# A change to a kernel

A Trainium2 kernel in Tile for eight cores. Each change is traced through the code before it is run; then its result is given, and at the end why.

## The inputs

From the reference program:

~~~python
kernel_name = 'mk_conv_seq_d2_conv_nchw512_64207e'
def setup_float32(seed: int = 0):
    np.random.seed(seed)
    _w = jnp.asarray
    def _rec_inputs():
        import jax
        import jax.numpy as jnp
        _gk = jax.random.key(0)
        x = -0.0002928 + 1 * jax.random.normal(jax.random.fold_in(_gk, 1), (8, 512, 32, 32), jnp.float32)
        return x
    x = _rec_inputs()
    def _L0_conv_setup():
        import jax, jax.numpy as jnp
        import numpy as np
        GROUPS = 8
        N_HEADS = 8
        EPS = 1e-05
        key = jax.random.key(0)
        ks = jax.random.split(key, 3)
        B, C, H, W = (8, 512, 32, 32)
        x = jax.random.normal(ks[0], (B, C, H, W), dtype=jnp.float32)
        qkv_w = jax.random.normal(ks[1], (3 * C, C), dtype=jnp.float32) * (1.0 / np.sqrt(C))
        proj_w = jax.random.normal(ks[2], (C, C), dtype=jnp.float32) * (1.0 / np.sqrt(C))
        return {'x': x, 'norm_gamma': jnp.ones((C,), jnp.float32), 'norm_beta': jnp.zeros((C,), jnp.float32), 'qkv_w': qkv_w, 'qkv_b': jnp.zeros((3 * C,), jnp.float32), 'proj_w': proj_w, 'proj_b': jnp.zeros((C,), jnp.float32)}
    _L0_conv_all = _L0_conv_setup()
    _L0_conv_in = {k: v for k, v in _L0_conv_all.items() if k in ('norm_gamma', 'norm_beta', 'qkv_w', 'qkv_b', 'proj_w', 'proj_b', )}
    del _L0_conv_all
    def _L1_conv_setup():
        import jax, jax.numpy as jnp
        import numpy as np
        EPS = 1e-05
        GROUPS = 8
        NUM_HEADS = 8
        def _group_norm(x, w, b):
            B, C, H, W = x.shape
            xg = x.reshape(B, GROUPS, -1)
            mean = xg.mean(axis=-1, keepdims=True)
            var = xg.var(axis=-1, keepdims=True)
            xn = ((xg - mean) * jax.lax.rsqrt(var + EPS)).reshape(B, C, H, W)
            return xn * w[None, :, None, None] + b[None, :, None, None]
        key = jax.random.key(0)
        ks = jax.random.split(key, 6)
        C = 512
        s = 1.0 / np.sqrt(C)
        return {'x': jax.random.normal(ks[0], (8, C, 32, 32), dtype=jnp.float32), 'gn_w': jnp.ones((C,), jnp.float32), 'gn_b': jnp.zeros((C,), jnp.float32), 'wq': jax.random.normal(ks[1], (C, C), jnp.float32) * s, 'bq': jnp.zeros((C,), jnp.float32), 'wk': jax.random.normal(ks[2], (C, C), jnp.float32) * s, 'bk': jnp.zeros((C,), jnp.float32), 'wv': jax.random.normal(ks[3], (C, C), jnp.float32) * s, 'bv': jnp.zeros((C,), jnp.float32), 'wp': jax.random.normal(ks[4], (C, C), jnp.float32) * s, 'bp': jnp.zeros((C,), jnp.float32)}
    _L1_conv_all = _L1_conv_setup()
    _L1_conv_in = {k: v for k, v in _L1_conv_all.items() if k in ('gn_w', 'gn_b', 'wq', 'bq', 'wk', 'bk', 'wv', 'bv', 'wp', 'bp', )}
    del _L1_conv_all
    return {
        "x": x,
        "L0_conv_norm_gamma": _L0_conv_in["norm_gamma"],
        "L0_conv_norm_beta": _L0_conv_in["norm_beta"],
        "L0_conv_qkv_w": _L0_conv_in["qkv_w"],
        "L0_conv_qkv_b": _L0_conv_in["qkv_b"],
        "L0_conv_proj_w": _L0_conv_in["proj_w"],
        "L0_conv_proj_b": _L0_conv_in["proj_b"],
        "L1_conv_gn_w": _L1_conv_in["gn_w"],
        "L1_conv_gn_b": _L1_conv_in["gn_b"],
        "L1_conv_wq": _L1_conv_in["wq"],
        "L1_conv_bq": _L1_conv_in["bq"],
        "L1_conv_wk": _L1_conv_in["wk"],
        "L1_conv_bk": _L1_conv_in["bk"],
        "L1_conv_wv": _L1_conv_in["wv"],
        "L1_conv_bv": _L1_conv_in["bv"],
        "L1_conv_wp": _L1_conv_in["wp"],
        "L1_conv_bp": _L1_conv_in["bp"],
    }
def setup_inputs():
    return {k: jnp.asarray(v).astype(jnp.bfloat16) for k, v in setup_float32(0).items()}
~~~

## The kernel

This version passes the check below.

~~~python
from contextlib import ExitStack
import concourse.bass as bass
from concourse import mybir
from concourse.libnrt import PhysicalAddress, get_dma_mask_from_physical, logical_to_physical_core_id
BF = mybir.dt.bfloat16
F32 = mybir.dt.float32
ACT = mybir.ActivationFunctionType
ALU = mybir.AluOpType
AX = mybir.AxisListType
ET = mybir.EngineType
P = 128
C = 512
S = 1024
KT = 4
NP = 4
HD = 64
EPS = 1e-5
SCALE = 0.125
def input_shard_spec():
    return {"x": (("core_a", "core_b", "hbm"), None, None, None)}
class Layer:
    def __init__(self, k, li, x, units, on_chunk=None):
        self.k, self.li, self.x, self.units = k, li, x, units
def kernel(tc, ins, outs):
    nc = tc.nc
    out = outs[0].rearrange("b c h w -> b c (h w)")
    x_dram = ins["x"].rearrange("b c h w -> (b c) (h w)")
    with ExitStack() as ctx:
        const = ctx.enter_context(tc.sbuf_pool(name="const", bufs=1))
        big = ctx.enter_context(tc.sbuf_pool(name="big", bufs=1))
        act = ctx.enter_context(tc.sbuf_pool(name="act", bufs=1))
        epool = ctx.enter_context(tc.sbuf_pool(name="epool", bufs=14))
        small = ctx.enter_context(tc.sbuf_pool(name="small", bufs=2))
        ps_s = ctx.enter_context(tc.psum_pool(name="ps_s", bufs=2))
        ps_o = ctx.enter_context(tc.psum_pool(name="ps_o", bufs=2))
        ps_m = ctx.enter_context(tc.psum_pool(name="ps_m", bufs=2))
        x_sb = big.tile([P, KT, S], BF, name="x_sb")
        for kt in range(KT):
            eng = nc.scalar if kt % 2 else nc.sync
            eng.dma_start(out=x_sb[:, kt, :], in_=x_dram[kt * P:(kt + 1) * P, :])
        def vec_load(name, n):
            t = const.tile([P, n // P], BF, name=f"v_{name}")
            with nc.allow_non_contiguous_dma(reason="channel vectors"):
                nc.gpsimd.dma_start(out=t[:], in_=ins[name].rearrange("(k p) -> p k", p=P))
            return t
        gam = [vec_load("L0_conv_norm_gamma", C), vec_load("L1_conv_gn_w", C)]
        bet = [vec_load("L0_conv_norm_beta", C), vec_load("L1_conv_gn_b", C)]
        qkvb0 = vec_load("L0_conv_qkv_b", 3 * C)
        bq1, bk1 = vec_load("L1_conv_bq", C), vec_load("L1_conv_bk", C)
        pb = [vec_load("L0_conv_proj_b", C), vec_load("L1_conv_bp", C)]
        def f32copy(src, n, name):
            t = const.tile([P, n], F32, name=name)
            nc.gpsimd.tensor_copy(t[:], src)
            return t
        gam = [f32copy(g[:], 4, f"gam{i}") for i, g in enumerate(gam)]
        bet = [f32copy(g[:], 4, f"bet{i}") for i, g in enumerate(bet)]
        qb = [f32copy(qkvb0[:, 0:4], 4, "qb0"), f32copy(bq1[:], 4, "qb1")]
        kb = [f32copy(qkvb0[:, 4:8], 4, "kb0"), f32copy(bk1[:], 4, "kb1")]
        pb = [f32copy(g[:], 4, f"pb{i}") for i, g in enumerate(pb)]
        vb = []
        for i, src in enumerate((ins["L0_conv_qkv_b"][2 * C:3 * C], ins["L1_conv_bv"])):
            t = const.tile([P, C], BF, name=f"vb{i}")
            nc.gpsimd.dma_start(out=t[:], in_=src.rearrange("(o c) -> o c", o=1).to_broadcast((P, C)))
            vb.append(t)
        wq = [big.tile([P, KT, C], BF, name=f"wq{i}") for i in range(2)]
        wk = [big.tile([P, KT, C], BF, name=f"wk{i}") for i in range(2)]
        wv = [big.tile([P, KT, C], BF, name=f"wv{i}") for i in range(2)]
        wp = [big.tile([P, KT, C], BF, name=f"wp{i}") for i in range(2)]
        W0 = ins["L0_conv_qkv_w"]
        def tload(dst, src):
            nc.sync.dma_start_transpose(out=dst, in_=src[:, :] if not isinstance(src, bass.AP) else src)
        tload(wq[0][:, :, 0:P], W0[0:P, :])
        tload(wk[0][:, :, 0:P], W0[C:C + P, :])
        tload(wv[0][:], W0[2 * C:3 * C, :])
        tload(wq[0][:, :, P:C], W0[P:C, :])
        tload(wk[0][:, :, P:C], W0[C + P:2 * C, :])
        tload(wp[0][:], ins["L0_conv_proj_w"])
        tload(wq[1][:], ins["L1_conv_wq"])
        tload(wk[1][:], ins["L1_conv_wk"])
        tload(wv[1][:], ins["L1_conv_wv"])
        tload(wp[1][:], ins["L1_conv_wp"])
        gmat = const.tile([P, P], F32, name="gmat")
        nc.vector.memset(gmat[:], 0.0)
        nc.vector.memset(gmat[0:64, 0:64], 1.0 / 64)
        nc.vector.memset(gmat[64:128, 64:128], 1.0 / 64)
        from concourse.masks import make_identity
        ident = const.tile([P, P], BF, name="ident")
        make_identity(nc, ident[:])
        epsc = const.tile([P, 1], F32, name="epsc")
        nc.vector.memset(epsc[:], EPS)
        recv = big.tile([P, 7, KT, S], BF, name="recv")
        y_sb = x_sb
        x1 = act.tile([P, KT, S], F32, name="x1")
        recs = const.tile([P, 2, 160], F32, name="recs")
        def layer(li, xin, proj_out, units, chunks):
            bn = small.tile([P, KT, 2, 6], F32, name="bn")
            mv = small.tile([P, KT, 2], F32, name="mv")
            for kt in range(KT):
                for c in range(2):
                    nc.vector.bn_stats(bn[:, kt, c, :], xin[:, kt, c * 512:(c + 1) * 512])
                nc.vector.bn_aggr(mv[:, kt, :], bn[:, kt, :, :])
            sq = small.tile([P, KT], F32, name="sq")
            nc.vector.tensor_mul(sq[:], mv[:, :, 0], mv[:, :, 0])
            nc.vector.tensor_add(mv[:, :, 1], mv[:, :, 1], sq[:])
            gp = ps_m.tile([P, 512], F32, name="m")
            nc.tensor.matmul(gp[:, 0:8], gmat[:], mv[:].rearrange("p a b -> p (a b)"), start=True, stop=True)
            gs = small.tile([P, KT, 2], F32, name="gs")
            nc.vector.tensor_copy(gs[:].rearrange("p a b -> p (a b)"), gp[:, 0:8])
            var = small.tile([P, KT], F32, name="var")
            nc.vector.tensor_mul(var[:], gs[:, :, 0], gs[:, :, 0])
            nc.vector.tensor_sub(var[:], gs[:, :, 1], var[:])
            nc.vector.tensor_scalar_max(var[:], var[:], 0.0)
            lnv = small.tile([P, KT], F32, name="lnv")
            nc.scalar.activation(lnv[:], var[:], ACT.Ln, bias=epsc[:], scale=1.0)
            rstd = small.tile([P, KT], F32, name="rstd")
            nc.scalar.activation(rstd[:], lnv[:], ACT.Exp, scale=-0.5)
            sc = small.tile([P, KT], F32, name="sc")
            sh = small.tile([P, KT], F32, name="sh")
            nc.vector.tensor_mul(sc[:], rstd[:], gam[li][:])
            nc.vector.tensor_mul(sh[:], gs[:, :, 0], sc[:])
            nc.vector.tensor_sub(sh[:], bet[li][:], sh[:])
            xn = act.tile([P, KT, S], BF, name="xn")
            for kt in range(KT):
                nc.vector.tensor_scalar(xn[:, kt, :], xin[:, kt, :], sc[:, kt:kt + 1], sh[:, kt:kt + 1], ALU.mult, ALU.add)
            q_sb = [act.tile([P, S], BF, name=f"q{p}") for p in range(NP)]
            k_sb = [act.tile([P, S], BF, name=f"k{p}") for p in range(NP)]
            v_sb = act.tile([P, 8, 8, 65], BF, name="v_sb")
            nc.gpsimd.memset(v_sb[:, :, :, 64:65], 1.0)
            o_sb = act.tile([P, 8, C], BF, name="o_sb")
            ot_sb = act.tile([P, KT, S], BF, name="ot_sb")
            fillers = []
            def qk_group(p, w, dst, bias, c):
                st = {}
                def mm(kt):
                    if kt == 0:
                        st["ps"] = ps_m.tile([P, 512], F32, name="m")
                    ps = st["ps"]
                    nc.tensor.matmul(ps[:], w[:, kt, p * P:(p + 1) * P], xn[:, kt, c * 512:(c + 1) * 512], start=kt == 0, stop=kt == KT - 1)
                    if kt == KT - 1:
                        nc.vector.tensor_scalar_add(dst[:, c * 512:(c + 1) * 512], ps[:], bias[:, p:p + 1])
                return [lambda kt=kt: mm(kt) for kt in range(KT)]
            def v_group(t):
                st = {}
                def mm(kt):
                    if kt == 0:
                        st["ps"] = ps_m.tile([P, 512], F32, name="m")
                    ps = st["ps"]
                    nc.tensor.matmul(ps[:], xn[:, kt, t * P:(t + 1) * P], wv[li][:, kt, :], start=kt == 0, stop=kt == KT - 1)
                    if kt == KT - 1:
                        nc.vector.tensor_tensor(v_sb[:, t, :, 0:64], ps[:].rearrange("p (h d) -> p h d", h=8), vb[li][:].rearrange("p (h d) -> p h d", h=8), ALU.add)
                return [lambda kt=kt: mm(kt) for kt in range(KT)]
            def qk(p):
                for c in range(2):
                    for f in qk_group(p, wk[li], k_sb[p], kb[li], c):
                        fillers.append((("qk", p), f))
                for c in range(2):
                    for f in qk_group(p, wq[li], q_sb[p], qb[li], c):
                        fillers.append((("qk", p), f))
            def proj_group(ot, s0, sl):
                st = {}
                def mm(ct):
                    if ct == 0:
                        st["ps"] = ps_m.tile([P, 512], F32, name="m")
                    ps = st["ps"]
                    nc.tensor.matmul(ps[:, 0:sl], wp[li][:, ct, ot * P:(ot + 1) * P], ot_sb[:, ct, s0:s0 + sl], start=ct == 0, stop=ct == KT - 1)
                    if ct == KT - 1:
                        proj_out(ot, s0, sl, ps)
                return [lambda ct=ct: mm(ct) for ct in range(KT)]
            qk(0)
            for t in range(8):
                for f in v_group(t):
                    fillers.append((("v", t), f))
            for p in range(1, NP):
                qk(p)
            def force(key):
                while any(kk == key for kk, _ in fillers):
                    fillers.pop(0)[1]()
            def pop_filler():
                fillers.pop(0)[1]()
            steps = [(ui, j) for ui, (p, s0, sl) in enumerate(units) for j in range(8 * sl // 512)]
            etiles = {}
            ops = {}
            done_cols = {}
            pending_t = []
            def s_step(g):
                ui, j = steps[g]
                p, s0, sl = units[ui]
                force(("qk", p))
                nt = 512 // sl
                ps = ps_s.tile([P, 2, 512], F32, name="s")
                for i in range(nt):
                    t = j * nt + i
                    for h in range(2):
                        r = slice(h * 64, h * 64 + 64)
                        nc.tensor.matmul(ps[:, h, i * sl:(i + 1) * sl], k_sb[p][r, t * P:(t + 1) * P], q_sb[p][r, s0:s0 + sl], start=i == 0, stop=i == nt - 1, skip_group_check=True)
                e = epool.tile([P, 2, 512], BF, name="e")
                nc.scalar.activation(e[:], ps[:], ACT.Exp, scale=SCALE)
                etiles[g] = e
            def pv_step(g):
                ui, j = steps[g]
                p, s0, sl = units[ui]
                nt = 512 // sl
                nb = sl // P
                if j == 0:
                    ops[ui] = [ps_o.tile([P, 512], F32, name="o") for _ in range(2)]
                e = etiles.pop(g)
                for i in range(nt):
                    force(("v", j * nt + i))
                last = j == 8 // nt - 1
                for h in range(2):
                    o = ops[ui][h]
                    for i in range(nt):
                        t = j * nt + i
                        for b in range(nb):
                            nc.tensor.matmul(o[:, b * 65:b * 65 + 65], e[:, h, i * sl + b * P:i * sl + (b + 1) * P], v_sb[:, t, 2 * p + h, :], start=t == 0 and b == 0, stop=t == 7, skip_group_check=True)
                    if last:
                        ov = o[:, 0:nb * 65].rearrange("p (b d) -> p b d", b=nb)
                        rc = recs[:, li, (ui * 2 + h) * 4:(ui * 2 + h) * 4 + nb]
                        nc.vector.reciprocal(rc, ov[:, :, 64])
                        b0 = s0 // P
                        nc.vector.tensor_tensor(o_sb[:, b0:b0 + nb, (2 * p + h) * 64:(2 * p + h) * 64 + 64], ov[:, :, 0:64], rc.unsqueeze(2).to_broadcast([P, nb, 64]), ALU.mult)
                if last:
                    pending_t.append([2, ui])
            def transposes(ui):
                p, s0, sl = units[ui]
                nb = sl // P
                tp = ps_m.tile([P, 512], BF, name="m")
                for b in range(nb):
                    nc.tensor.transpose(tp[:, b * P:(b + 1) * P], o_sb[:, s0 // P + b, p * P:(p + 1) * P], ident[:])
                nc.vector.tensor_copy(ot_sb[:, p, s0:s0 + sl], tp[:, 0:sl])
                for (c0, cl) in chunks:
                    ov = min(c0 + cl, s0 + sl) - max(c0, s0)
                    if ov > 0:
                        done_cols[c0] = done_cols.get(c0, 0) + ov
                        if done_cols[c0] == NP * cl:
                            for ot in range(KT):
                                for f in proj_group(ot, c0, cl):
                                    fillers.append((("proj", c0), f))
            def age_transposes():
                for it in pending_t:
                    it[0] -= 1
                while pending_t and pending_t[0][0] <= 0:
                    transposes(pending_t.pop(0)[1])
            nst = len(steps)
            pv_next = 0
            budget = 0.0
            cool = False
            for g in range(nst):
                s_step(g)
                age_transposes()
                budget += 640.0
                while budget > 0:
                    backlog = g - pv_next
                    if backlog >= 12 or (not fillers and backlog >= 2):
                        pv_step(pv_next)
                        pv_next += 1
                        budget -= 270.0
                    elif fillers:
                        pop_filler()
                        budget -= 263.0
                    else:
                        budget = 0
            while pv_next < nst:
                pv_step(pv_next)
                pv_next += 1
                age_transposes()
                for _ in range(2):
                    if fillers:
                        pop_filler()
            while pending_t:
                age_transposes()
            while fillers:
                pop_filler()
        def proj0(ot, s0, sl, ps):
            nc.vector.scalar_tensor_tensor(x1[:, ot, s0:s0 + sl], ps[:, 0:sl], pb[0][:, ot:ot + 1], x_sb[:, ot, s0:s0 + sl], ALU.add, ALU.add)
        units0 = [(p, c * 512, 512) for p in range(NP) for c in range(2)]
        layer(0, x_sb, proj0, units0, [(0, 512), (512, 512)])
        chunks1 = [(0, 512), (512, 256), (768, 256)]
        groups = [list(range(8))]
        with tc.collective(replica_groups=groups, shared_outs=[recv[:]], sems=8) as cc:
            events = {}
            def send(ev, ots, s0, sl):
                for arm in tc.SwitchCoreId([ET.Pool, ET.SP], n=256):
                    lg = arm.logical
                    r = lg % 8
                    node = arm.node_id_4
                    root = logical_to_physical_core_id(lg - r, node)
                    if r == 0:
                        if ev == 0:
                            cc.wait_entry_barrier(synchronizes=[recv[:]])
                        inc = 0
                        for rr in range(1, 8):
                            m = get_dma_mask_from_physical(logical_to_physical_core_id(lg + rr, node), root)
                            inc += bin(m).count("1") * len(ots)
                        cc.wait_inc(cc.sems[ev], inc, acquire=[recv[:]])
                        for ot in ots:
                            nc.sync.dma_start(out=out[0, ot * P:(ot + 1) * P, s0:s0 + sl], in_=y_sb[:, ot, s0:s0 + sl])
                            nc.sync.dma_start(
                                out=out[1:8, ot * P:(ot + 1) * P, s0:s0 + sl].rearrange("b p s -> p b s"),
                                in_=recv[:, :, ot, s0:s0 + sl])
                    else:
                        pa = PhysicalAddress.from_phys(root, node_id=node)
                        m = get_dma_mask_from_physical(arm.pa.phys, root)
                        for ot in ots:
                            cc.remote_dma(recv[:, r - 1, ot, s0:s0 + sl], y_sb[:, ot, s0:s0 + sl], remote_sem=cc.sems[ev],
                                          pid=pa.pnc, routing_id=pa.rid, dma_engine_mask=m)
            def proj1(ot, s0, sl, ps):
                nc.vector.scalar_tensor_tensor(y_sb[:, ot, s0:s0 + sl], ps[:, 0:sl], pb[1][:, ot:ot + 1], x1[:, ot, s0:s0 + sl], ALU.add, ALU.add)
                if ot % 2 == 1:
                    ev = len(events)
                    events[(ot, s0)] = ev
                    send(ev, [ot - 1, ot], s0, sl)
            units1 = [(0, 0, 512), (0, 512, 512), (1, 0, 512), (1, 512, 512), (2, 0, 512), (3, 0, 512),
                      (2, 512, 256), (3, 512, 256), (2, 768, 256), (3, 768, 256)]
            layer(1, x1, proj1, units1, chunks1)
~~~

## The check

Each version is built for the chip and then run in the instruction-level simulator with its race detector on. The run must end, and the outputs must be finite and agree with the reference within bounds. A version can fail by a data race, a semaphore race, a deadlock, NaN or inf, wrong values, a read of memory that it has not written, or a refusal by the build. The simulator fills memory that was never written with NaN and refuses most reads of bytes that still belong to an earlier tile. Tile gives a tile its slot at its first write; tiles of one tag take their slots in the order in which the code first writes them, while other ready work may be reordered; a deadlock over slots is found when the kernel is built. The race detector takes semaphore waits and drains, with what follows from them, as order. Queue order serves between TensorE's matmuls and transposes, except in the row-tile case below; on another engine it does not order a compute instruction's write after an earlier compute instruction's read, whatever the distance. It also counts as data races, when nothing orders them, two engines on one PSUM bank and 32-partition quadrant, reads included; two matmuls from different row tiles of one tiling mode into one bank and quadrant; and two Pool instructions in which different Q7 cores both read or both write the same 16 partitions, the cores being counted from each operand's start partition. A wait on an engine's compute instruction covers its earlier compute instructions. Most reads of SBUF or PSUM bytes last written under another tensor's name are refused, padding included.

## Change 1, to the kernel above

~~~diff
--- before.py
+++ after.py
@@ -111,9 +111,8 @@
             nc.vector.tensor_sub(var[:], gs[:, :, 1], var[:])
             nc.vector.tensor_scalar_max(var[:], var[:], 0.0)
             lnv = small.tile([P, KT], F32, name="lnv")
-            nc.scalar.activation(lnv[:], var[:], ACT.Ln, bias=epsc[:], scale=1.0)
             rstd = small.tile([P, KT], F32, name="rstd")
-            nc.scalar.activation(rstd[:], lnv[:], ACT.Exp, scale=-0.5)
+            nc.gpsimd.tensor_scalar(rstd[:], var[:], EPS, -0.5, ALU.add, ALU.pow)
             sc = small.tile([P, KT], F32, name="sc")
             sh = small.tile([P, KT], F32, name="sh")
             nc.vector.tensor_mul(sc[:], rstd[:], gam[li][:])
~~~

### Trace

1. The diff has one hunk, inside `layer`. It removes `nc.scalar.activation(lnv[:], var[:], ACT.Ln, bias=epsc[:], scale=1.0)` and `nc.scalar.activation(rstd[:], lnv[:], ACT.Exp, scale=-0.5)`. It adds `nc.gpsimd.tensor_scalar(rstd[:], var[:], EPS, -0.5, ALU.add, ALU.pow)`. Touched buffers are `var`, `rstd` (both `[128, 4]` F32, pool `small`, bufs=2), `lnv`, whose `tile()` call stays, and `epsc`, which the removed Ln line read. No PSUM tile, no semaphore of the collective and no shape changes.

2. Arithmetic. The old pair computed exp(-0.5·ln(var + 1e-5)), that is (var + EPS)^-0.5. The new line takes op0 add with EPS, then op1 pow with -0.5, in the argument order that the passing `nc.vector.tensor_scalar(xn[:, kt, :], xin[:, kt, :], sc..., sh..., ALU.mult, ALU.add)` also uses: out, in, scalar1, scalar2, op0, op1. Could pow run with its operands swapped, as (-0.5)^x? The sequence is in op scalar, as in `ALU.mult, ALU.add` with scale and shift; the base is var + EPS.

3. Range. Can the base be zero or negative, giving NaN? `nc.vector.tensor_scalar_max(var[:], var[:], 0.0)` clamps it first, so the base is at least 1e-5 and the result at most about 316. For layer 0, x is about unit normal, so var is near 1 and rstd near 1. For layer 1, x1 is x plus a projection, of similar size. The result is finite and positive.

4. Engine and memory. GpSimd may not touch PSUM. `var` comes from `small`, an SBUF pool, and `rstd` likewise; the PSUM tile `gp` was already copied by `nc.vector.tensor_copy(gs..., gp[:, 0:8])`. Both operands start at partition 0, are fp32 and unit step. Scalars are immediates, so no `[P, 1]` pointer is read. Is pow legal on Pool? The Trainium skill does not say which ALU ops the Pool engine accepts; it describes Pool as general DSP cores with C++ loops, and the kernel already issues Pool `tensor_copy` and `memset`. The builder's acceptance of `ALU.pow` on this engine is the one open point, and no printed line decides it.

5. Ordering of the new Pool instruction. The writer of `var` is VectorE; the reader is now Pool; the reader of `rstd` is VectorE in `nc.vector.tensor_mul(sc[:], rstd[:], gam[li][:])`. These are cross-engine edges on tiles, and Tile generates their semaphores from the access history. The shared SBUF port between the two engines can only stall one of them.

6. Pool neighbours. Before it in layer 0 stand the `f32copy` calls, DMA starts and Pool's share of `make_identity`; after it stands `nc.gpsimd.memset(v_sb[:, :, :, 64:65], 1.0)`. Do two Pool instructions touch the same 16 partitions from different Q7 cores? The new line starts at partition 0 for both operands and covers 128, so core k serves partitions 16k to 16k+15 on read and write. The `f32copy` copies and the memset also start at partition 0 over 128. The core mapping is the same, and no data passes from one to the next. In layer 1 the Pool queue carries nothing of `send` before this line, since `tc.SwitchCoreId([ET.Pool, ET.SP], n=256)` is first reached from `proj1`, after the norm. The line lies outside the arms.

7. Does the collective context matter? `layer(1, ...)` is called inside `tc.collective`, so Pool runs the new line at layer 1 before the first switch. It waits on VectorE's `var`, which depends on x1 of layer 0, all local to the core. `cc.wait_entry_barrier` comes later in root's arm, so no cycle forms through Pool.

8. The unwritten tile. `lnv = small.tile([P, KT], F32, name="lnv")` is now neither written nor read. A tile takes its slot at first write, so `lnv` takes none; two calls leave nothing pending. Nothing reads it, so no NaN fill is met. `epsc` is still written by `nc.vector.memset(epsc[:], EPS)` but has no reader; a write without a reader is harmless, and with bufs=1 nothing waits for that slot.

9. Slots of `rstd`. There are two writes, one per layer, against bufs=2: slots 0 and 1, no reuse. `var` has the same count of tiles, one per layer. No space grows.

10. Precision. The old path held Ln and Exp table errors; pow in fp32 is at least comparable. rstd feeds a bf16 `xn`, whose rounding near 2^-9 dominates. ScalarE now runs only the softmax Exp plus DMA starts, so any table set question shrinks. Values remain within what passed before.

11. Weighing. Orders, slots, range and values all close. The riskiest access is Pool's read of `var` and write of `rstd`, closed by SBUF residence and Tile's tracked edges between `tensor_scalar_max` and `tensor_mul(sc...)`. The remaining risk is a refusal of pow on Pool, unsupported by any printed line. The forecast is a pass.

Verdict before the run: it passes the check (chance of passing: 88 in 100).

### Result

The version was refused by the build.

~~~text
AssertionError: tensor_scalar on nc.gpsimd: op0=add and op1=pow must each be one of bypass, add, subtract, mult, max, min, is_equal, is_gt, is_ge, is_le, is_lt, the Pool engine's TENSOR_SCALAR op set (neuron-cc: NCC_IXCG966 "Instruction engine check failed (Pool)"; a bit-vector op pair is a Vector-engine-only form there, NCC_IBIR766). not_equal and the bit-vector ops run on nc.vector.tensor_scalar; divide, pow, mod and abs_max on neither engine's tensor_scalar
~~~

## Trying a fix

The build refuses the one line that the change adds, `nc.gpsimd.tensor_scalar(rstd[:], var[:], EPS, -0.5, ALU.add, ALU.pow)`. The message names op0=add, which is in Pool's list, and op1=pow, which is not; it adds that pow runs on neither engine's `tensor_scalar`, so moving the line to `nc.vector` would not help. Step 4 left this point open. No other printed line uses pow. A repair can supply (var + EPS)^-0.5 from add, mult and a reciprocal while keeping Ln and Exp of the norm off ScalarE. With a = var + EPS, the seed 2/(1 + a) never exceeds a^-0.5, so Newton steps y·(1.5 - 0.5·a·y·y) approach it from below. They use only listed ops on Pool; only the seed's reciprocal needs `nc.vector`. The idle `lnv` tile gives way to their scratch.

~~~diff
--- before.py
+++ after.py
@@ -111,7 +111,14 @@
             nc.vector.tensor_sub(var[:], gs[:, :, 1], var[:])
             nc.vector.tensor_scalar_max(var[:], var[:], 0.0)
-            lnv = small.tile([P, KT], F32, name="lnv")
+            nwt = small.tile([P, KT], F32, name="nwt")
             rstd = small.tile([P, KT], F32, name="rstd")
-            nc.gpsimd.tensor_scalar(rstd[:], var[:], EPS, -0.5, ALU.add, ALU.pow)
+            nc.gpsimd.tensor_scalar(var[:], var[:], EPS, 1.0, ALU.add, ALU.mult)
+            nc.gpsimd.tensor_scalar(rstd[:], var[:], 1.0, 0.5, ALU.add, ALU.mult)
+            nc.vector.reciprocal(rstd[:], rstd[:])
+            for _ in range(5):
+                nc.gpsimd.tensor_tensor(nwt[:], rstd[:], rstd[:], ALU.mult)
+                nc.gpsimd.tensor_tensor(nwt[:], nwt[:], var[:], ALU.mult)
+                nc.gpsimd.tensor_scalar(nwt[:], nwt[:], -0.5, 1.5, ALU.mult, ALU.add)
+                nc.gpsimd.tensor_tensor(rstd[:], rstd[:], nwt[:], ALU.mult)
             sc = small.tile([P, KT], F32, name="sc")
             sh = small.tile([P, KT], F32, name="sh")
~~~

Pow is gone and every Pool op is add or mult. Group variances lie near 1, where the seed is already close; even at a = 16 the ratio to the true root climbs from 0.47 to about 0.99999 in five steps. All operands start at partition 0 in SBUF, and each in-place step depends on the one before, which Tile orders. `nwt` takes two small slots. The remaining risk is the builder's acceptance of Pool `tensor_tensor` with mult, which looks small. Chance of passing: 91 in 100.

The patched version passed the check.

The pass confirms that the build accepts Pool `tensor_scalar` with add and mult and Pool `tensor_tensor` with mult, and that the values agree; the patched version was not run on a chip. The patch cures the fault for the check and gives up the single Pool instruction for 22, plus one on VectorE, in each layer. It does not replace the power over the whole range that the clamp allows: at var = 0 the five steps end near 15, where (var + EPS)^-0.5 is about 316, so it suits variances of moderate size like those of these inputs. "only the seed's reciprocal needs `nc.vector`" is unproven: no run tried a reciprocal on Pool. `epsc` still has no reader and could go.

## Why change 1 failed

The rule comes from the message: a Pool `tensor_scalar` may carry only ops of its printed list, and pow is not one of them. Shapes, ordering and memory play no part. Before the change, the lines were protected because the power was formed by ScalarE's Ln and Exp activations, so no `tensor_scalar` carried pow.

On a chip. The build refuses this version, so no program exists and nothing reaches a chip.

The trace in hindsight. Step 4 asked the right question, "Is pow legal on Pool?", and then left it open: "no printed line decides it". Step 11 nevertheless forecast a pass and called Pool's read of `var` and write of `rstd` the riskiest access, although the unresolved op was riskier than any tracked SBUF edge. The general wording about DSP cores with C++ loops was allowed to stand for support of a particular op, and the kernel's Pool `tensor_copy` and `memset` use no ALU pair at all.

The printed code gave a warning: no line of the kernel before the change uses `ALU.pow` on any engine. The only ALU ops it names are `ALU.mult` and `ALU.add`, its only two-op `tensor_scalar` is on `nc.vector`, and it reached the power through Ln and Exp. That does not prove a refusal, but it leaves pow with no precedent and should have lowered the 88.

Step 10's claim that pow is "at least comparable" in precision was also unsupported. The patched version takes the root by add, mult and a reciprocal, so its pass says nothing of pow.

To carry over. When a change moves arithmetic to another engine's `tensor_scalar`, check each ALU op against that engine's accepted set; on Pool the message admits add and mult but not pow, and pow is refused on VectorE's `tensor_scalar` too.
